# A change to a kernel

A Trainium2 kernel in raw Bass. Each change is traced through the code before it is run; then its result is given, and at the end why.

## The inputs

The reference program's inputs, by name, type and shape:

~~~text
x: float32 [4, 256, 256]
ctx_512: float32 [4, 256, 64]
g_xattn: float32 [1]
g_ffn: float32 [1]
L0_xattn_W0: float32 [8, 64, 32]
L0_xattn_a_self0: float32 [8, 32]
L0_xattn_a_neigh0: float32 [8, 32]
L0_xattn_b0: float32 [8, 32]
L0_xattn_W1: float32 [8, 256, 32]
L0_xattn_a_self1: float32 [8, 32]
L0_xattn_a_neigh1: float32 [8, 32]
L0_xattn_b1: float32 [8, 32]
L0_ffn_Wg1: float32 [8, 256]
L0_ffn_Wg2: float32 [8, 8]
L0_ffn_Wup: float32 [8, 128, 256]
L0_ffn_bup: float32 [8, 128]
L0_ffn_Wdown: float32 [8, 256, 128]
L0_ffn_bdown: float32 [8, 256]
~~~

## The kernel

This version passes the check below. Parts that the changes do not touch are left out, as marked.

~~~python
from contextlib import ExitStack
import numpy as np
import concourse.bass as bass
from concourse import mybir
ALU = mybir.AluOpType
ACT = mybir.ActivationFunctionType
AX = mybir.AxisListType
F32 = mybir.dt.float32
F32R = mybir.dt.float32r
BF16 = mybir.dt.bfloat16
I32 = mybir.dt.int32
U32 = mybir.dt.uint32
P = 128
B, N, D = 4, 256, 256
FIN = 64
H, FO = 8, 32
E, HE = 8, 128
T = B * N
NT = T // P
C = N // P
# ... lines 21 to 25 left out
HID_SLOTS = 4
# ... lines 27 to 35 left out
def build(nc, x, ctx_t, w0, small, w1, bias_2, b0_r, b1_r, wup, wdown, bdown_2, check_w, avec, out):
    with ExitStack() as stack:
        def sb(name, shape, dt=F32):
            return stack.enter_context(nc.sbuf_tensor(name, shape, dt))
        def sem(name):
            return stack.enter_context(nc.semaphore(name))
        x_sb = sb("x_sb", [P, NT, D])
# ... lines 43 to 48 left out
        gates = sb("gates", [P, 2])
# ... lines 50 to 53 left out
        wdown_sb = sb("wdown_sb", [P, E, D])
        bdown_sb = sb("bdown_sb", [P, D])
# ... lines 56 to 58 left out
        wdown_hi, wdown_lo = sb("wdown_hi", [P, E, D], F32R), sb("wdown_lo", [P, E, D], F32R)
        bdown_parts = sb("bdown_parts", [P, D], F32R)
# ... lines 61 to 63 left out
        ident_bf = sb("ident_bf", [P, P], BF16)
        ones = sb("ones", [P, P])
        ones_r = sb("ones_r", [P, N], F32R)
        pick = sb("pick", [P, E, P], F32R)
        expert_no = sb("expert_no", [P, E])
# ... lines 69 to 78 stand in the diff
        peaks = sb("peaks", [P, P])
        peak_max = sb("peak_max", [P, 1])
# ... lines 81 to 98 left out
        xn = sb("xn", [P, NT, D])
        xt_hi, xt_lo = sb("xt_hi", [P, B, C, N], F32R), sb("xt_lo", [P, B, C, N], F32R)
# ... lines 101 to 105 left out
        lidx = sb("lidx", [P, NT, 8], U32)
# ... lines 107 to 115 left out
        score_t = sb("score_t", [P, B, N], F32R)
        act_sb = sb("act_sb", [P, SILU_SLOTS, N])
        hid = sb("hid", [P, 2, N])
        hid_hi, hid_lo = sb("hid_hi", [P, HID_SLOTS, N], F32R), sb("hid_lo", [P, HID_SLOTS, N], F32R)
        out_sb = sb("out_sb", [P, NT, D])
        pick_f = out_sb[:, 0:E * P // D, :].rearrange("k a (b n) -> k (a b) n", n=P)
        def slots(t):
            flat = t.rearrange("p b c n -> p (b c n)") if len(t.shape) == 4 else t.rearrange("p a b -> p (a b)")
            return [flat[:, k * C * N:(k + 1) * C * N].rearrange("p (c n) -> p c n", c=C) for k in range(4)]
        gz, gexp, pr, alpha_t = slots(elu_exp[:])
# ... lines 126 to 137 left out
        nmax = sb("nmax", [P, C])
        psum_p = sb("psum_p", [P, C])
# ... lines 140 to 146 stand in the diff
            sem(n) for n in ("ctx_ld", "ctx2_ld", "w0_ld", "small_ld", "w1_ld", "bias_ld", "wup_ld", "wdown_ld", "bdown_ld", "check_ld"))
        warm_rdy, warm_mm = sem("warm_rdy"), sem("warm_mm")
        raw_zero, ident_bf_rdy, ident_rdy, pick_raw, pick_rdy, consts_rdy, ones_r_rdy, gates_rdy, bias_zero, bdown_zero, score_zero, ctx_ones = (
            sem(n) for n in ("raw_zero", "ident_bf_rdy", "ident_rdy", "pick_raw", "pick_rdy", "consts_rdy", "ones_r_rdy",
                             "gates_rdy", "bias_zero", "bdown_zero", "score_zero", "ctx_ones"))
        wup_hi_rdy, wup_lo_rdy = sem("wup_hi_rdy"), sem("wup_lo_rdy")
# ... lines 153 to 161 stand in the diff
        peaks_part, peaks_rdy, peaks_mm, peak_max_rdy, peak_diag_rdy, peaks_all_mm, peaks_all_rdy = (
            sem(n) for n in ("peaks_part", "peaks_rdy", "peaks_mm", "peak_max_rdy", "peak_diag_rdy", "peaks_all_mm",
                             "peaks_all_rdy"))
        check_step, xsq_rdy, flag_step, good_rdy, good_mm, flag_rdy = (
            sem(n) for n in ("check_step", "xsq_rdy", "flag_step", "good_rdy", "good_mm", "flag_rdy"))
        stat_rdy, mv_rdy, veps_rdy, rstd_rdy, shift_rdy, xn_rdy, xn2_rdy, xt_mm, xt_hi_rdy, xt_lo_rdy = (
            sem(n) for n in ("stat_rdy", "mv_rdy", "veps_rdy", "rstd_rdy", "shift_rdy", "xn_rdy", "xn2_rdy", "xt_mm",
                             "xt_hi_rdy", "xt_lo_rdy"))
        gate_mm, gate_in_rdy, gate_h_rdy, logit_step, ldiff_rdy, lidx_rdy, lth_rdy, score_step, first_step, score_rdy, score_mm, score_t_rdy = (
            sem(n) for n in ("gate_mm", "gate_in_rdy", "gate_h_rdy", "logit_step", "ldiff_rdy", "lidx_rdy", "lth_rdy",
                             "score_step", "first_step", "score_rdy", "score_mm", "score_t_rdy"))
        up_mm, pick_mm, silu_rdy, hid_rdy, hid_hi_rdy, hid_lo_rdy, down_mm, first_half_mm, out_rdy, stored = (
            sem(n) for n in ("up_mm", "pick_mm", "silu_rdy", "hid_rdy", "hid_hi_rdy", "hid_lo_rdy", "down_mm", "first_half_mm", "out_rdy",
                             "stored"))
        g_bc_ld, g_graph_ld, g_stat, g_mv, g_vec, g_sqrt, g_feat_mm, g_feat, g_diag, g_row_mm, g_max, g_exp = (
            sem(n) for n in ("g_bc_ld", "g_graph_ld", "g_stat", "g_mv", "g_vec", "g_sqrt", "g_feat_mm", "g_feat", "g_diag",
                             "g_row_mm", "g_max", "g_exp"))
        g_alpha, g_alpha_mm, g_alpha_t, g_out_mm, g_z, g_neg, g_zexp, g_h, g_h_mm, g_h_t, g_xa = (
            sem(n) for n in ("g_alpha", "g_alpha_mm", "g_alpha_t", "g_out_mm", "g_z", "g_neg", "g_zexp", "g_h", "g_h_mm",
# ... lines 181 to 188 left out
        def pair(b):
            return slice(C * b, C * b + C)
        def act_out(n):
# ... lines 192 to 199 stand in the diff
            return slice(q * EQ * HE, (q + 1) * EQ * HE), slice(q * EQ, (q + 1) * EQ)
        def on_general(eng, body):
# ... lines 202 to 209 left out
        def _(sp):
            def load_x(b):
                sp.dma_start(x_sb[:, pair(b), :], x[b].rearrange("(c p) d -> p c d", p=P)).then_inc(x_in[b], 16)
            sp.dma_start(w0_sb[:], w0).then_inc(w0_ld, 16)
            load_x(0)
            sp.dma_start(w1_sb[:], w1).then_inc(w1_ld, 16)
            load_x(1)
            sp.wait_ge(bias_zero, 1)
            sp.dma_start(bias_sb[0:33:32, :], bias_2).then_inc(bias_ld, 16)
            load_x(2)
            sp.dma_start(small_sb[:], small).then_inc(small_ld, 16)
            load_x(3)
            sp.dma_start(wup_sb[:], wup).then_inc(wup_ld, 16)
            sp.dma_start(wdown_sb[:], wdown).then_inc(wdown_ld, 16)
            sp.wait_ge(bdown_zero, 1)
            sp.dma_start(bdown_sb[0:2 * E, :], bdown_2).then_inc(bdown_ld, 16)
# ... lines 226 to 231 stand in the diff
                    sp.dma_start(out[b].rearrange("(c p) d -> p c d", p=P), out_sb[:, pair(b), :]).then_inc(stored, 16)
                for t in range(C):
                    sp.wait_ge(out_rdy, NT * (run + 1) - C + t + 1)
                    sp.dma_start(out[B - 1, t * P:(t + 1) * P, :], out_sb[:, NT - C + t, :]).then_inc(stored, 16)
                sp.wait_ge(stored, 16 * (B - 1 + C) * (run + 1))
            store(0)
            def general():
                sp.dma_start(b_bc[:, 0, :], b0_r.broadcast_to([P, H * FO])).then_inc(g_bc_ld, 16)
                sp.dma_start(b_bc[:, 1, :], b1_r.broadcast_to([P, H * FO])).then_inc(g_bc_ld, 16)
                for k in range(4):
                    sp.dma_start(a_bc[k][:, 0, :], avec[k].rearrange("h o -> (h o)").rearrange("(a n) -> a n", a=1)
                                 .broadcast_to([P, H * FO])).then_inc(g_bc_ld, 16)
                with sp.Fori(0, B) as b:
                    sp.wait_ge(g_xa, b + 1)
                    sp.dma_start(ctxt_b, ctx_t[:, bass.ds(b * N, N)]).then_inc(g_graph_ld, 16)
                store(1)
            on_general(sp, general)
        def row_power(pool, run, b):
            nb = run * B + b
            pool.wait_ge(veps_rdy, 2 * nb + 2)
            nc.gpsimd.tensor_tensor(rstd[:, pair(b)], veps[:, pair(b)], powers[:, 0:C], ALU.pow).then_inc(rstd_rdy, 1)
            pool.wait_ge(rstd_rdy, nb + 1)
            nc.gpsimd.tensor_tensor(shift[:, pair(b)], nmean[:, pair(b)], rstd[:, pair(b)], ALU.mult).then_inc(shift_rdy, 1)
        def scores(pool, run, b):
            nb = run * B + b
            r = pair(b)
# ... lines 258 to 264 left out
            pool.wait_ge(lidx_rdy, C * (nb + 1))
            link(nc.gpsimd.tensor_copy(lidx_f[:, r, 0:2], lidx[:, r, 0:2]))
            pool.wait_ge(lth_rdy, nb + 1)
            link(nc.gpsimd.tensor_scalar(prob[:, 0, r], lth[:, r], 0.5, 0.5, ALU.mult, ALU.add), False)
            link(nc.gpsimd.tensor_scalar(prob[:, 1, r], lth[:, r], -0.5, 0.5, ALU.mult, ALU.add))
            for k in range(2):
                for t in range(C * b, C * b + C):
                    link(nc.gpsimd.tensor_scalar(hit[:, k, t, :], expert_no[:], lidx_f[:, t, k:k + 1], prob[:, k, t:t + 1],
                                                 ALU.is_equal, ALU.mult), k == 1 and t == C * b + C - 1)
# ... lines 274 to 277 left out
            if nb == 1:
# ... lines 279 to 286 left out
        def _(pool):
            nc.gpsimd.memset(ident_bf[:], 0.0).then_inc(raw_zero, 1)
# ... lines 289 to 291 left out
            nc.gpsimd.affine_select(out=ident_bf[:], in_=ident_bf[:], compare_op=ALU.not_equal, fill=1.0, base=0,
                                    pattern=[[-1, P]], channel_multiplier=1).then_inc(ident_bf_rdy, 1)
# ... lines 294 to 302 left out
                           allow_small_or_imprecise_dtypes=True).then_inc(consts_rdy, 1)
            nc.gpsimd.memset(ones[:], 1.0).then_inc(consts_rdy, 1)
# ... lines 305 to 319 stand in the diff
                nc.gpsimd.tensor_tensor(wup_lo[:, :, cols], wup_sb[:, :, cols], wup_hi[:, :, cols].bitcast(F32),
                                        ALU.subtract).then_inc(wup_lo_rdy, 1)
            def wdown_part(q):
                _, es = quarter(q)
# ... lines 324 to 336 stand in the diff
            pool.wait_ge(bdown_ld, 32)
            nc.gpsimd.tensor_copy(bdown_parts[:], bdown_sb[:]).then_inc(bdown_hi_rdy, 1)
            pool.wait_ge(bdown_hi_rdy, 1)
            nc.gpsimd.tensor_tensor(bdown_parts[32:KS, :], bdown_sb[32:KS, :], bdown_parts[32:KS, :].bitcast(F32),
                                    ALU.subtract).then_inc(bdown_rdy, 1)
            pool.wait_ge(bdown_rdy, 1)
            wdown_part(2)
            wdown_part(3)
# ... lines 345 to 369 left out
            def check_rows():
                pool.wait_ge(xsq_rdy, NT)
                ts(rms[:], xsq[:], 1.0 / D, EPS, ALU.mult, ALU.add)
                tt(rms[:], rms[:], powers[:, NT:2 * NT], ALU.pow)
                tt(lead[:], top[:, :, 0], top[:, :, 1], ALU.subtract)
                ts(size[:], top[:, :, 0], -1.0, 0.0, ALU.mult, ALU.max)
# ... lines 376 to 393 left out
        def act_xt(act, run, b):
            act.wait_ge(xt_mm, run * B + b + 1)
            nc.scalar.copy(xt_hi[:, b, :, :], both(XT)).then_inc(xt_hi_rdy, 1)
# ... lines 397 to 401 left out
        def act_gate(act, run, b):
            act.wait_ge(gate_in_rdy, run * B + b + 1)
            nc.scalar.activation(gate_h[:, pair(b), :], gate_in[:, pair(b), :], ACT.Tanh).then_inc(gate_h_rdy, 1)
        def act_diff(act, run, b):
            act.wait_ge(ldiff_rdy, run * B + b + 1)
            nc.scalar.activation(lth[:, pair(b)], ldiff[:, pair(b)], ACT.Tanh, scale=0.5).then_inc(lth_rdy, 1)
        def act_silu(act, run, k):
# ... lines 409 to 412 left out
            nc.scalar.activation(act_out(n), bank[:, UP[n % 2], 0:N], ACT.Silu,
                                 bias=bup_sb[:, k % E:k % E + 1]).then_inc(silu_rdy, 1)
        def act_hid(act, run, k):
# ... lines 416 to 419 left out
            nc.scalar.copy(hid_hi[:, n % HID_SLOTS, :], hid[:, n % 2, :]).then_inc(hid_hi_rdy, 1)
        def act_experts(act, run, extra):
            for i in range(STEPS + PICK_LAG):
                b, e = i // E, i % E
                if i < STEPS:
                    act_silu(act, run, i)
                    if b >= 1 and e == 2:
                        act_gate(act, run, b)
                    if b >= 1 and e == 3:
                        act_diff(act, run, b)
                if i >= PICK_LAG:
                    act_hid(act, run, i - PICK_LAG)
                if e == 2 and b + 1 < B:
                    act_norm(act, run, b + 1, range(C))
                if e == 4 and b + 1 < B:
                    act_xt(act, run, b + 1)
                for step in extra.get(i, ()):
                    step()
                if run == 0 and 12 <= i < 12 + NT:
                    t = i - 12
                    nc.scalar.activation(out_sq(t), x_sb[:, t, :], ACT.Square, accum_out=xsq[:, t:t + 1]).then_inc(xsq_rdy, 1)
# ... lines 441 to 443 left out
        def _(act):
            act.dma_start(ctx_sb[0:FIN, 0:N], ctx_t[:, 0:N]).then_inc(ctx_ld, 16)
            act.dma_start(ctx_sb[0:FIN, N:T], ctx_t[:, N:T]).then_inc(ctx2_ld, 16)
            nc.scalar.preload_act_table(ACT.Exp)
# ... lines 448 to 459 stand in the diff
            def exp0(b):
                act.wait_ge(neg0_rdy, b + 1)
                nc.scalar.activation(elu_exp[:, b, :, :], elu_exp[:, b, :, :], ACT.Exp, scale=-1.0).then_inc(exp0_rdy, 1)
            def minus1(b):
                act.wait_ge(feat1_mm, b + 1)
                nc.scalar.activation(elu_exp[:, b, :, :], both(FEAT1[b]), ACT.Relu, scale=-1.0).then_inc(neg1_rdy, 1)
            def exp1(b):
                act.wait_ge(neg1_rdy, b + 1)
                nc.scalar.activation(elu_exp[:, b, :, :], elu_exp[:, b, :, :], ACT.Exp, scale=-1.0).then_inc(exp1_rdy, 1)
            def wdown_part(q):
                _, es = quarter(q)
                act.wait_ge(wdown_ld, 16)
                nc.scalar.copy(wdown_hi[:, es, :], wdown_sb[:, es, :]).then_inc(wdown_hi_rdy, 1)
            def wup_part(q):
                cols, _ = quarter(q)
                act.wait_ge(wup_ld, 16)
                nc.scalar.copy(wup_hi[:, :, cols], wup_sb[:, :, cols]).then_inc(wup_hi_rdy, 1)
            minus0(0)
            exp0(0)
# ... lines 479 to 501 stand in the diff
            exp1(2)
            act_gate(act, 0, 0)
            minus1(3)
            act_diff(act, 0, 0)
# ... lines 506 to 512 stand in the diff
                    act.wait_ge(g_vec, b * VEC_GRAPH + 1)
                    nc.scalar.activation(grstd[:], gve[:], ACT.Sqrt).then_inc(g_sqrt, 1)
                    for l in range(2):
                        act.wait_ge(g_feat_mm, b * 2 + (l + 1))
                        nc.scalar.copy(feat, bank[:, 0, :]).then_inc(g_feat, 1)
                        with act.Fori(0, H) as h:
                            turn = b * (2 * H) + h + (l * H + 1)
                            act.wait_ge(g_max, turn)
# ... lines 521 to 523 left out
                            act.wait_ge(g_alpha_mm, turn)
                            nc.scalar.copy(alpha_t, bank[:, 2, :]).then_inc(g_alpha_t, 1)
# ... lines 526 to 529 left out
                        if l == 0:
                            act.wait_ge(g_h_mm, b + 1)
                            nc.scalar.copy(gh_t, bank[:, 4, :]).then_inc(g_h_t, 1)
# ... lines 533 to 536 left out
                act_experts(act, 1, {})
            on_general(act, general)
        def pe_xt(pe, run, b):
# ... lines 540 to 546 stand in the diff
            pe.wait_ge(xn2_rdy, run * (NT - 1) + C * (b + 1) - 1)
            for c in range(C):
                for t in range(C):
                    mm = nc.tensor.transpose(both(XT)[:, c, t * P:(t + 1) * P], xn[:, C * b + t, c * P:(c + 1) * P], ident[:])
            mm.then_inc(xt_mm, 1)
        def pe_gate(pe, run, b):
            nb = run * B + b
            if nb == 0:
                pe.wait_ge(wg1_lo_rdy, 1)
            else:
                pe.wait_ge(score_t_rdy, nb)
            pe.wait_ge(xt_lo_rdy, nb + 1)
            for t in range(C):
                dst = bank[:, ROUTE, t * 2 * E:(t + 1) * 2 * E]
                for c in range(C):
                    nc.tensor.matmul(dst, xt_hi[:, b, c, t * P:(t + 1) * P], wg1_parts[:, c, :], start=(c == 0), stop=False)
                    mm = nc.tensor.matmul(dst, xt_lo[:, b, c, t * P:(t + 1) * P], wg1_parts[:, c, :],
                                          start=False, stop=(c == C - 1))
            mm.then_inc(gate_mm, 1)
        def pe_score(pe, run, b):
            pe.wait_ge(score_rdy, 2 * (run * B + b + 1))
            for t in range(C):
                mm = nc.tensor.transpose(bank[:, ROUTE, t * P:(t + 1) * P],
                                         score_parts[:, C * b + t, :, :].rearrange("p a e -> p (a e)"), ident[:])
            mm.then_inc(score_mm, 1)
        def pe_peaks_turn(pe):
            pe.wait_ge(peaks_rdy, 1)
            pe.wait_ge(gate_in_rdy, 3)
            nc.tensor.transpose(bank[:, ROUTE, CHECK_COL:CHECK_COL + P], peaks[:], ident[:]).then_inc(peaks_mm, 1)
        def pe_peaks_spread(pe):
            pe.wait_ge(peak_diag_rdy, 1)
            nc.tensor.matmul(bank[:, ROUTE, CHECK_COL:CHECK_COL + 8], ones[:], peak_diag[:, 0:8],
                             start=True, stop=True).then_inc(peaks_all_mm, 1)
        def pe_good_count(pe):
            pe.wait_ge(good_rdy, 1)
            pe.wait_ge(score_t_rdy, B)
            nc.tensor.matmul(bank[:, ROUTE, CHECK_COL:CHECK_COL + NT], ones[:], good[:],
                             start=True, stop=True).then_inc(good_mm, 1)
        def pe_up(pe, run, k):
            n = run * STEPS + k
            b, e = k // E, k % E
            cols = slice(e * HE, (e + 1) * HE)
            if n >= 2:
                pe.wait_ge(silu_rdy, n - 1)
            else:
                pe.wait_ge(xa_rdy, n + 1)
# ... lines 593 to 596 left out
            dst = bank[:, UP[n % 2], 0:N]
            for c in range(C):
                nc.tensor.matmul(dst, wup_hi[:, c, cols], xt_hi[:, b, c, :], start=(c == 0), stop=False)
                nc.tensor.matmul(dst, wup_lo[:, c, cols], xt_hi[:, b, c, :], start=False, stop=False)
            if e == 0:
                pe.wait_ge(xt_lo_rdy, run * B + b + 1)
            for c in range(C):
                mm = nc.tensor.matmul(dst, wup_hi[:, c, cols], xt_lo[:, b, c, :], start=False, stop=(c == C - 1))
            mm.then_inc(up_mm, 1)
        def pe_pick(pe, run, k):
            n = run * STEPS + k
            b, e = k // E, k % E
            if e == 0:
# ... lines 610 to 619 stand in the diff
        def pe_down(pe, run, k):
            n = run * STEPS + k
            b, e = k // E, k % E
            nb = run * B + b
            if n == 0:
                pe.wait_ge(bdown_rdy, 1)
# ... lines 626 to 632 stand in the diff
            pe.wait_ge(hid_lo_rdy, n + 1)
            if e == 0 and b == B - 1:
                pe.wait_ge(silu_rdy, (run + 1) * STEPS - 1)
            for t in range(C):
                dst = down_sums(b, t)
                part = slice(t * P, (t + 1) * P)
                if e == 0:
                    nc.tensor.matmul(dst, score_t[:, b, part], bdown_parts[:], start=(t == 0 or b == B - 1), stop=False,
                                     skip_group_check=True)
                nc.tensor.matmul(dst, hid_hi[:, n % HID_SLOTS, part], wdown_hi[:, e, :], start=False, stop=False, skip_group_check=True)
                nc.tensor.matmul(dst, hid_hi[:, n % HID_SLOTS, part], wdown_lo[:, e, :], start=False, stop=False, skip_group_check=True)
                mm = nc.tensor.matmul(dst, hid_lo[:, n % HID_SLOTS, part], wdown_hi[:, e, :], start=False,
                                      stop=(e == E - 1), skip_group_check=True)
                if k == STEPS - 1 and t == 0:
                    mm.then_inc(first_half_mm, 1)
            mm.then_inc(down_mm, 1)
        def pe_experts(pe, run, extra):
            for i in range(STEPS + DOWN_LAG):
                b, e = i // E, i % E
                if i < STEPS:
                    pe_up(pe, run, i)
                if PICK_LAG <= i < STEPS + PICK_LAG:
                    pe_pick(pe, run, i - PICK_LAG)
                for step in extra.get(i, ()):
                    step()
                if e == 0 and 1 <= b < B:
                    pe_gate(pe, run, b)
                if i >= DOWN_LAG:
                    pe_down(pe, run, i - DOWN_LAG)
                if e == 4 and b + 1 < B:
                    pe_xt(pe, run, b + 1)
                if b < B and e == SCORE_PLACE[b]:
                    if run == 0 and b == 2:
                        pe.wait_ge(peaks_all_rdy, 1)
                    pe_score(pe, run, b)
                if run == 0 and i == 2 * E + 2:
                    pe_peaks_turn(pe)
                if run == 0 and i == 2 * E + 4:
                    pe_peaks_spread(pe)
                if run == 0 and i == STEPS + 5:
# ... lines 673 to 704 stand in the diff
                if b == 0:
                    pe.wait_ge(w0_ld, 16)
# ... lines 707 to 710 left out
                for c in range(C):
                    mm = nc.tensor.matmul(both(FEAT0[b])[:, c, :], w0_sb[:, c * P:(c + 1) * P], ctx_sb[:, b * N:(b + 1) * N],
                                          start=True, stop=True)
                mm.then_inc(feat0_mm, 1)
            def feat1(b, t):
# ... lines 716 to 723 stand in the diff
                if (b, t) == (0, 0):
                    pe.wait_ge(ones_r_rdy, 1)
                    pe.wait_ge(bias_rdy, 1)
# ... lines 727 to 750 stand in the diff
            mm.then_inc(warm_mm, 1)
# ... lines 752 to 779 stand in the diff
                        if l == 0:
                            pe.wait_ge(g_graph_ld, b * 16 + 16)
                        else:
                            pe.wait_ge(g_h_t, b + 1)
                        for j in range(C):
                            dst = bank[:, 0, j * D:(j + 1) * D]
                            if l == 0:
                                mm = nc.tensor.matmul(dst, ctxt_b[:, j * P:(j + 1) * P], w0_sb[0:FIN, :], start=True, stop=True)
                            else:
                                for c in range(C):
                                    mm = nc.tensor.matmul(dst, gh_t[:, c, j * P:(j + 1) * P], w1_sb[:, c, :],
                                                          start=(c == 0), stop=(c == C - 1))
                        mm.then_inc(g_feat_mm, 1)
                        with pe.Fori(0, H) as h:
                            turn = b * (2 * H) + h + (l * H + 1)
                            pe.wait_ge(g_diag, turn)
                            for j in range(C):
                                mm = nc.tensor.matmul(bank[:, 1, j * P:(j + 1) * P], ones[:], diag[:, j, :],
                                                      start=True, stop=True)
                            mm.then_inc(g_row_mm, 1)
                            pe.wait_ge(g_alpha, turn * 2)
                            for i in range(C):
                                for j in range(C):
                                    mm = nc.tensor.transpose(bank[:, 2, j * N + i * P:j * N + (i + 1) * P],
                                                             alpha[:, i, j * P:(j + 1) * P], ident[:])
                            mm.then_inc(g_alpha_mm, 1)
                            pe.wait_ge(g_alpha_t, turn)
                            for i in range(C):
                                for j in range(C):
                                    mm = nc.tensor.matmul(bank[:, 3, bass.ds(h * FO + i * D, FO)],
                                                          alpha_t[:, j, i * P:(i + 1) * P],
                                                          feat[:, j, bass.ds(h * FO, FO)],
                                                          start=(j == 0), stop=(j == C - 1))
                            mm.then_inc(g_out_mm, 1)
                        if l == 0:
                            pe.wait_ge(g_h, b * 2 + 1)
                            for i in range(C):
                                for c in range(C):
                                    mm = nc.tensor.transpose(bank[:, 4, c * N + i * P:c * N + (i + 1) * P],
                                                             gh[:, i, c * P:(c + 1) * P], ident[:])
                            mm.then_inc(g_h_mm, 1)
# ... lines 821 to 824 left out
        def dve_stats(dve, run, b):
            for t in range(C * b, C * b + C):
                if run == 0:
                    dve.wait_ge(xa_rdy, t + 1)
                nc.vector.bn_stats(stat[:, t, :], xa[:, t, :]).then_inc(stat_rdy, 1)
            for t in range(C * b, C * b + C):
                dve.wait_ge(stat_rdy, NT * run + t + 1)
                nc.vector.bn_aggr(mv[:, t, :], stat[:, t, :]).then_inc(mv_rdy, 1)
            dve.wait_ge(mv_rdy, C * (run * B + b + 1))
            nc.vector.tensor_scalar(veps[:, pair(b)], mv[:, pair(b), 1], EPS, None, ALU.add).then_inc(veps_rdy, 1)
            nc.vector.tensor_scalar(nmean[:, pair(b)], mv[:, pair(b), 0], -1.0, None, ALU.mult).then_inc(veps_rdy, 1)
# ... lines 836 to 839 left out
        def dve_xt(dve, run, b):
            dve.wait_ge(xt_hi_rdy, run * B + b + 1)
            nc.vector.tensor_tensor(xt_lo[:, b, :, :], both(XT), xt_hi[:, b, :, :].bitcast(F32), ALU.subtract).then_inc(xt_lo_rdy, 1)
# ... lines 843 to 847 left out
        def dve_logits(dve, run, b):
            nb = run * B + b
# ... lines 850 to 856 left out
            dve.wait_ge(gate_h_rdy, nb + 1)
# ... lines 858 to 864 left out
            for t in range(C * b, C * b + C):
                nc.vector.max_index(lidx[:, t, :], ltop[:, t, :], logits[:, t, :]).then_inc(lidx_rdy, 1)
# ... lines 867 to 898 left out
        def dve_scores(dve, run, b):
            dve.wait_ge(score_mm, run * B + b + 1)
            nc.vector.tensor_copy(score_t[:, b, :], bank[:, ROUTE, 0:N]).then_inc(score_t_rdy, 1)
# ... lines 902 to 917 left out
        def dve_finish(dve, run, b):
# ... lines 919 to 924 left out
            for t in range(C):
                if (b, t) == (B - 1, 1):
                    dve.wait_ge(down_mm, (run + 1) * STEPS)
                nc.vector.scalar_tensor_tensor(out=out_sb[:, C * b + t, :], in0=down_sums(b, t),
                                               scalar=gates[:, 1:2], in1=xa[:, C * b + t, :],
                                               op0=ALU.mult, op1=ALU.add).then_inc(out_rdy, 1)
        def dve_experts(dve, run, extra):
            for i in range(STEPS + PICK_LAG + 1):
                b, e = i // E, i % E
                if PICK_LAG <= i < STEPS + PICK_LAG:
                    dve_weigh(dve, run, i - PICK_LAG)
                if i > PICK_LAG:
                    dve_weigh_lo(dve, run, i - PICK_LAG - 1)
                if e == 1 and 1 <= b < B:
                    dve_gate_sum(dve, run, b)
                if e == 2 and 1 <= b < B:
                    dve_logits(dve, run, b)
                for step in extra.get(i, ()):
                    step()
                if e == 4 and b >= 2:
                    dve_finish(dve, run, b - 2)
                if b + 1 < B and e == (5 if b else 1):
                    dve_xt(dve, run, b + 1)
                if b < B and e == SCORE_PLACE[b]:
                    dve_scores(dve, run, b)
            dve_finish(dve, run, B - 1)
        @block.vector
        def _(dve):
# ... lines 953 to 958 left out
            nc.vector.memset(peaks[:], 0.0).then_inc(peaks_part, 1)
            def rows_top(b):
# ... lines 961 to 974 stand in the diff
                                               in1=both(FEAT0[b]), op0=ALU.add, op1=ALU.max).then_inc(h1_rdy, 1)
            def elu1(b):
                dve.wait_ge(exp1_rdy, b + 1)
                nc.vector.scalar_tensor_tensor(out=elu_exp[:, b, :, :], in0=elu_exp[:, b, :, :], scalar=-1.0,
                                               in1=both(FEAT1[b]), op0=ALU.add, op1=ALU.max).then_inc(z_rdy, 1)
            def gated(b):
# ... lines 981 to 1013 stand in the diff
            dve.wait_ge(wg1_hi_rdy, 1)
            nc.vector.tensor_tensor(wg1_parts[:, :, E:2 * E], wg1_sb, wg1_parts[:, :, 0:E].bitcast(F32),
# ... lines 1016 to 1029 stand in the diff
                dve.wait_ge(check_ld, 32)
                dve.wait_ge(peaks_part, 1)
                nc.vector.tensor_reduce(peaks[0:FIN, 0:1], ctx_sb[0:FIN, :], AX.X, ALU.max, apply_absolute_value=True).then_inc(peaks_part, 1)
# ... lines 1033 to 1039 left out
            def check_peak_max():
                dve.wait_ge(peaks_mm, 1)
                nc.vector.tensor_reduce(peak_max[:], bank[:, ROUTE, CHECK_COL:CHECK_COL + P], AX.X, ALU.max
# ... lines 1043 to 1045 left out
            def check_peaks_all():
                dve.wait_ge(peaks_all_mm, 1)
                nc.vector.tensor_copy(peaks_all[:], bank[:, ROUTE, CHECK_COL:CHECK_COL + 8]).then_inc(peaks_all_rdy, 1)
            def check_flag():
                dve.wait_ge(good_mm, 1)
                nc.vector.tensor_reduce(flag_f[:], bank[:, ROUTE, CHECK_COL:CHECK_COL + NT], AX.X, ALU.min).then_inc(flag_step, 1)
                dve.wait_ge(flag_step, 1)
# ... lines 1053 to 1060 stand in the diff
                for t in range(NT):
                    nc.vector.bn_stats(xstat[:, t, :], x_sb[:, t, :]).then_inc(g_stat, 1)
# ... lines 1063 to 1066 left out
                with dve.Fori(0, B) as b:
# ... lines 1068 to 1071 left out
                    link(nc.vector.tensor_scalar(gve[:], xmv[:, bass.ds(b * C, C), 1], EPS, None, ALU.add), g0 + 1)
                    dve.wait_ge(g_sqrt, b + 1)
                    link(nc.vector.reciprocal(grstd[:], grstd[:]), g0 + 2)
                    for c in range(C):
                        rows = x_sb[:, bass.ds(b * C + c, 1), :].rearrange("p a n -> p (a n)")
                        link(nc.vector.tensor_scalar(mask[:, c, :], rows, xmv[:, bass.ds(b * C + c, 1), 0],
# ... lines 1078 to 1081 left out
                    for l in range(2):
# ... lines 1083 to 1092 left out
                        with dve.Fori(0, H) as h:
                            turn = b * (2 * H) + h + (l * H + 1)
# ... lines 1095 to 1099 left out
                            dve.wait_ge(g_row_mm, turn)
# ... lines 1101 to 1107 left out
                            dve.wait_ge(g_exp, turn * 2)
# ... lines 1109 to 1173 left out
    args.append(nc.dram_tensor(_OUT[0], _OUT[1], F32, kind="ExternalOutput").ap())
# ... lines 1175 to 1180 left out
~~~

## The check

Each version is built for the chip and then run in the instruction-level simulator with its race detector on. The run must end, and the outputs must be finite and agree with the reference within bounds. A version can fail by a data race, a semaphore race, a deadlock, NaN or inf, wrong values, a read of memory that it has not written, or a refusal by the build. The simulator fills memory that was never written with NaN and refuses most reads of bytes that still belong to an earlier tile.

## Change 1, to the kernel above

~~~diff
--- before.py
+++ after.py
@@ -69,10 +69,14 @@
         warm_in = sb("warm_in", [P, N], F32R)
         powers = sb("powers", [P, 2 * NT])
         top = sb("top", [P, NT, 8])
-        onehot = sb("onehot", [P, NT, N], BF16)
-        onehot_t = sb("onehot_t", [P, B, C, N], BF16)
+        onehot = sb("onehot", [P, C, N], BF16)
+        onehot_t = sb("onehot_t", [P, C, N], BF16)
         source = sb("source", [P, C, N])
-        source_next = sb("source_next", [P, B - 1, C, N])
+        leader = sb("leader", [P, NT, 8], U32)
+        leader2 = sb("leader2", [P, NT, 1], U32)
+        rows = sb("rows", [P, B - 1, C, N])
+        leader_hbm = [nc.dram_tensor(f"leader_hbm{b}", [N, 1], U32) for b in range(1, B)]
+        z_hbm = [nc.dram_tensor(f"z_hbm{b}", [N, D], F32) for b in range(1, B)]
         elu_exp = sb("elu_exp", [P, B, C, N])
         h1 = sb("h1", [P, B, C, N])
         xa = sb("xa", [P, NT, D])
@@ -140,7 +144,7 @@
         rsum = sb("rsum", [P, C])
         bank = stack.enter_context(nc.psum_tensor("bank", [P, 8, 512], F32))
         CHECK_COL = C * P
-        TURN, TWICE, FEAT0, FEAT1, GATHER = (2, 2, 2, 7), (0, 0, 6, 7), (6, 7, 4, 6), (1, 3, 1, 3), ((4, 5), (1, 1), (6, 6), (7, 7))
+        TURN, TWICE, FEAT0, FEAT1, GATHER = 2, 0, (6, 7, 4, 6), (1, 3, 7, 6), (4, 5)
         XT, ROUTE, UP, PICK, DOWN = 0, 2, (4, 5), (1, 3), (6, 7)
         x_in = [sem(f"x_in{b}") for b in range(B)]
         ctx_ld, ctx2_ld, w0_ld, small_ld, w1_ld, bias_ld, wup_ld, wdown_ld, bdown_ld, check_ld = (
@@ -153,9 +157,11 @@
         wdown_hi_rdy, wdown_lo_rdy, bdown_hi_rdy, bdown_rdy, wg1_hi_rdy, wg1_lo_rdy, bias_hi_rdy, bias_rdy = (
             sem(n) for n in ("wdown_hi_rdy", "wdown_lo_rdy", "bdown_hi_rdy", "bdown_rdy", "wg1_hi_rdy", "wg1_lo_rdy",
                              "bias_hi_rdy", "bias_rdy"))
-        top_rdy, onehot_rdy, onehot2_rdy, turn_mm, onehot_t_rdy, onehot_t2_rdy, twice_mm, source0_rdy, source_rdy = (
-            sem(n) for n in ("top_rdy", "onehot_rdy", "onehot2_rdy", "turn_mm", "onehot_t_rdy", "onehot_t2_rdy", "twice_mm",
-                             "source0_rdy", "source_rdy"))
+        top_rdy, onehot_rdy, turn_mm, onehot_t_rdy, twice_mm, source_rdy = (
+            sem(n) for n in ("top_rdy", "onehot_rdy", "turn_mm", "onehot_t_rdy", "twice_mm", "source_rdy"))
+        leader_rdy = sem("leader_rdy")
+        leader_st, leader2_ld, z_st, rows_ld = ([sem(f"{n}{b}") for b in range(1, B)]
+                                                for n in ("leader_st", "leader2_ld", "z_st", "rows_ld"))
         feat0_mm, neg0_rdy, exp0_rdy, h1_rdy = (sem(n) for n in ("feat0_mm", "neg0_rdy", "exp0_rdy", "h1_rdy"))
         feat1_mm, neg1_rdy, exp1_rdy, z_rdy, gather_mm, xa_rdy = (
             sem(n) for n in ("feat1_mm", "neg1_rdy", "exp1_rdy", "z_rdy", "gather_mm", "xa_rdy"))
@@ -192,8 +198,8 @@
             return act_sb[:, n % SILU_SLOTS, :]
         def down_sums(b, t):
             return bank[:, UP[0], 0:D] if (b, t) == (B - 1, 1) else bank[:, DOWN[b % 2], t * D:(t + 1) * D]
-        def turned_bank(b):
-            return bank[:, TURN[b], 0:N].bitcast(BF16).rearrange("p (c n) -> p c n", c=C)
+        def turned_bank():
+            return bank[:, TURN, 0:N].bitcast(BF16).rearrange("p (c n) -> p c n", c=C)
         def both(k):
             return bank[:, k, :].rearrange("p (c n) -> p c n", c=C)
         def quarter(q):
@@ -226,6 +232,12 @@
             sp.dma_start(bdown_sb[32:KS, :], bdown_2).then_inc(bdown_ld, 16)
             sp.dma_start(check_sb[:], check_w).then_inc(check_ld, 16)
             sp.dma_start(a_sb[:], avec.rearrange("k h o -> h k o")).then_inc(check_ld, 16)
+            for b in range(1, B):
+                sp.wait_ge(leader_rdy, C * b)
+                sp.dma_start(leader_hbm[b - 1][:].rearrange("(c p) a -> p c a", p=P), leader[:, pair(b), 0:1]).then_inc(leader_st[b - 1], 16)
+            for b in range(1, B):
+                sp.wait_ge(z_rdy, b + 1)
+                sp.dma_start(z_hbm[b - 1][:].rearrange("(c p) d -> p c d", p=P), elu_exp[:, b, :, :]).then_inc(z_st[b - 1], 16)
             def store(run):
                 for b in range(B - 1):
                     sp.wait_ge(out_rdy, NT * run + C * (b + 1))
@@ -305,15 +317,19 @@
             nc.gpsimd.memset(powers[:, 0:NT], -0.5).then_inc(consts_rdy, 1)
             nc.gpsimd.memset(powers[:, NT:2 * NT], 0.5).then_inc(consts_rdy, 1)
             pool.wait_ge(consts_rdy, 4)
-            def rows_onehot(b):
+            def leaders(b):
+                pool.wait_ge(leader_st[b - 1], 16)
                 for t in range(C * b, C * b + C):
-                    pool.wait_ge(top_rdy, t + 1)
-                    nc.gpsimd.tensor_scalar(onehot[:, t, :], x_sb[:, t, :], top[:, t, 0:1], None,
-                                            ALU.is_equal).then_inc(onehot2_rdy, 1)
+                    nc.gpsimd.indirect_dma_start(leader2[:, t, :], None, leader_hbm[b - 1][:],
+                                                 bass.IndirectOffsetOnAxis(leader[:, t, 0:1], 0)).then_inc(leader2_ld[b - 1], 16)
+            def fetch(b):
+                pool.wait_ge(leader2_ld[b - 1], 16 * C)
+                pool.wait_ge(z_st[b - 1], 16)
+                for t in range(C):
+                    nc.gpsimd.indirect_dma_start(rows[:, b - 1, t, :], None, z_hbm[b - 1][:],
+                                                 bass.IndirectOffsetOnAxis(leader2[:, C * b + t, :], 0)).then_inc(rows_ld[b - 1], 16)
             pool.wait_ge(pick_raw, 2)
             nc.gpsimd.tensor_copy(pick[:], pick_f).then_inc(pick_rdy, 1)
-            rows_onehot(1)
-            rows_onehot(2)
             def wup_part(q):
                 cols, _ = quarter(q)
                 pool.wait_ge(wup_hi_rdy, q + 1)
@@ -324,13 +340,18 @@
                 pool.wait_ge(wdown_hi_rdy, q + 1)
                 nc.gpsimd.tensor_tensor(wdown_lo[:, es, :], wdown_sb[:, es, :], wdown_hi[:, es, :].bitcast(F32),
                                         ALU.subtract).then_inc(wdown_lo_rdy, 1)
+            leaders(1)
             wup_part(0)
+            leaders(2)
             row_power(pool, 0, 0)
-            rows_onehot(3)
+            leaders(3)
             wup_part(1)
+            fetch(1)
             wup_part(2)
+            fetch(2)
+            wup_part(3)
             row_power(pool, 0, 1)
-            wup_part(3)
+            fetch(3)
             wdown_part(0)
             wdown_part(1)
             row_power(pool, 0, 2)
@@ -448,12 +469,9 @@
             def bias_part():
                 act.wait_ge(bias_ld, 16)
                 nc.scalar.copy(bias_parts[:], bias_sb[:]).then_inc(bias_hi_rdy, 1)
-            def turned(b):
-                act.wait_ge(turn_mm, b + 1)
-                nc.scalar.copy(onehot_t[:, b, :, :], turned_bank(b)).then_inc(onehot_t_rdy, 1)
-            def source_copy(b):
-                act.wait_ge(twice_mm, b + 1)
-                nc.scalar.copy(source_next[:, b - 1, :, :], both(TWICE[b])).then_inc(source_rdy, 1)
+            def turned():
+                act.wait_ge(turn_mm, 1)
+                nc.scalar.copy(onehot_t[:], turned_bank()).then_inc(onehot_t_rdy, 1)
             def minus0(b):
                 act.wait_ge(feat0_mm, b + 1)
                 nc.scalar.activation(elu_exp[:, b, :, :], both(FEAT0[b]), ACT.Relu, scale=-1.0).then_inc(neg0_rdy, 1)
@@ -479,23 +497,20 @@
             bias_part()
             minus0(1)
             exp0(1)
-            turned(0)
+            turned()
             minus0(2)
             exp0(2)
             minus1(0)
             exp1(0)
-            turned(1)
             minus0(3)
             exp0(3)
             act.wait_ge(small_ld, 16)
             nc.scalar.activation(gates[:], small_sb[:, PK_GATE:PK_BUP], ACT.Tanh).then_inc(gates_rdy, 1)
             wup_part(0)
             wup_part(1)
-            source_copy(1)
             minus1(1)
             act_norm(act, 0, 0, (1,))
             exp1(1)
-            source_copy(2)
             act_xt(act, 0, 0)
             wup_part(2)
             minus1(2)
@@ -506,7 +521,7 @@
             exp1(3)
             nc.scalar.preload_act_table(ACT.Silu)
             wup_part(3)
-            act_experts(act, 0, {0: [lambda: source_copy(3)], 1: [lambda: wdown_part(0)],
+            act_experts(act, 0, {1: [lambda: wdown_part(0)],
                                  3: [lambda: wdown_part(1)], 5: [lambda: wdown_part(2)], 7: [lambda: wdown_part(3)]})
             def general():
                 with act.Fori(0, B) as b:
@@ -540,7 +555,6 @@
             nb = run * B + b
             if nb == 0:
                 pe.wait_ge(ident_rdy, 1)
-                pe.wait_ge(source_rdy, 1)
             else:
                 pe.wait_ge(xt_lo_rdy, nb)
             pe.wait_ge(xn_rdy, run + 1)
@@ -610,10 +624,8 @@
                 pe.wait_ge(score_t_rdy, run * B + b + 1)
             if n == 0:
                 pe.wait_ge(pick_rdy, 1)
-            if n == 0:
-                pe.wait_ge(xa_rdy, 2 * C)
             if n == 1:
-                pe.wait_ge(z_rdy, B)
+                pe.wait_ge(z_rdy, 2)
             if n >= 2:
                 pe.wait_ge(hid_rdy, n - 1)
             nc.tensor.matmul(bank[:, PICK[n % 2], 0:N], pick[:, e, :], score_t[:, b, :], start=True, stop=True).then_inc(pick_mm, 1)
@@ -626,7 +638,7 @@
             if n < E and n % EQ == 0:
                 pe.wait_ge(wdown_lo_rdy, n // EQ + 1)
             if e == 0 and nb < 2:
-                pe.wait_ge(xa_rdy, C * (3 + nb))
+                pe.wait_ge(z_rdy, B - nb)
             if e == 0 and nb >= 2:
                 pe.wait_ge(out_rdy, (nb - 1) * C)
             pe.wait_ge(hid_hi_rdy, n + 1)
@@ -673,32 +685,19 @@
                     pe_good_count(pe)
         @block.tensor
         def _(pe):
-            def turn(b):
-                if b == 0:
-                    pe.wait_ge(ident_bf_rdy, 1)
-                elif b < 3:
-                    pe.wait_ge(onehot_t_rdy, b)
-                if b == 0:
-                    pe.wait_ge(onehot_rdy, C)
-                else:
-                    pe.wait_ge(onehot2_rdy, C * b)
+            def turn():
+                pe.wait_ge(ident_bf_rdy, 1)
+                pe.wait_ge(onehot_rdy, C)
                 for i in range(C):
                     for j in range(C):
-                        mm = nc.tensor.transpose(turned_bank(b)[:, j, i * P:(i + 1) * P],
-                                                 onehot[:, C * b + i, j * P:(j + 1) * P], ident_bf[:])
+                        mm = nc.tensor.transpose(turned_bank()[:, j, i * P:(i + 1) * P],
+                                                 onehot[:, i, j * P:(j + 1) * P], ident_bf[:])
                 mm.then_inc(turn_mm, 1)
-            def twice_part(b):
-                if b == 1:
-                    pe.wait_ge(source0_rdy, 1)
-                if b == 2:
-                    pe.wait_ge(h1_rdy, B)
-                if b < 2:
-                    pe.wait_ge(onehot_t_rdy, b + 1)
-                else:
-                    pe.wait_ge(onehot_t2_rdy, b - 1)
+            def twice():
+                pe.wait_ge(onehot_t_rdy, 1)
                 for j in range(C):
                     for k in range(C):
-                        mm = nc.tensor.matmul(both(TWICE[b])[:, j, :], onehot[:, C * b + k, j * P:(j + 1) * P], onehot_t[:, b, k, :],
+                        mm = nc.tensor.matmul(both(TWICE)[:, j, :], onehot[:, k, j * P:(j + 1) * P], onehot_t[:, k, :],
                                               start=(k == 0), stop=(k == C - 1))
                 mm.then_inc(twice_mm, 1)
             def feat0(b):
@@ -716,8 +715,6 @@
                 if (b, t) == (0, 0):
                     pe.wait_ge(w1_ld, 16)
                 pe.wait_ge(h1_rdy, b + 1)
-                if b >= 2:
-                    pe.wait_ge(z_rdy, b - 1)
                 dst = bank[:, FEAT1[b], t * D:(t + 1) * D]
                 for c in range(C):
                     nc.tensor.matmul(dst, h1[:, b, c, t * P:(t + 1) * P], w1_sb[:, c, :], start=(c == 0), stop=False)
@@ -727,24 +724,15 @@
                 mm = nc.tensor.matmul(dst, ones_r[:, 0:P], bias_parts[:], start=False, stop=True)
                 if t == C - 1:
                     mm.then_inc(feat1_mm, 1)
-            def gather(b):
-                if b == 0:
-                    pe.wait_ge(h1_rdy, 3)
-                if b == 1:
-                    pe.wait_ge(z_rdy, 3)
-                if b == 0:
-                    pe.wait_ge(source0_rdy, 1)
-                else:
-                    pe.wait_ge(source_rdy, b)
-                pe.wait_ge(z_rdy, b + 1)
+            def gather():
+                pe.wait_ge(h1_rdy, 3)
+                pe.wait_ge(source_rdy, 1)
+                pe.wait_ge(z_rdy, 1)
                 for t in range(C):
-                    dst = bank[:, GATHER[b][t], t * D:(t + 1) * D]
-                    rows = slice(t * P, (t + 1) * P)
+                    dst = bank[:, GATHER[t], t * D:(t + 1) * D]
                     for j in range(C):
-                        hot = source[:, j, rows] if b == 0 else source_next[:, b - 1, j, rows]
-                        mm = nc.tensor.matmul(dst, hot, elu_exp[:, b, j, :], start=(j == 0), stop=(j == C - 1))
-                    if b == 0 or t == C - 1:
-                        mm.then_inc(gather_mm, 1)
+                        mm = nc.tensor.matmul(dst, source[:, j, t * P:(t + 1) * P], elu_exp[:, 0, j, :], start=(j == 0), stop=(j == C - 1))
+                    mm.then_inc(gather_mm, 1)
             pe.wait_ge(warm_rdy, 1)
             for _ in range(WARM_MMS):
                 mm = nc.tensor.matmul(bank[:, FEAT1[1], 0:N], warm_in[:, 0:P], warm_in[:], start=True, stop=True)
@@ -752,28 +740,21 @@
             feat0(0)
             feat0(1)
             feat0(2)
-            turn(0)
+            turn()
             feat1(0, 0)
             feat1(0, 1)
-            twice_part(0)
+            twice()
             feat0(3)
-            turn(1)
             feat1(1, 0)
-            gather(0)
-            twice_part(1)
+            gather()
             feat1(1, 1)
-            turn(2)
             feat1(2, 0)
-            twice_part(2)
+            feat1(2, 1)
             pe_xt(pe, 0, 0)
-            feat1(2, 1)
-            turn(3)
             feat1(3, 0)
             pe_gate(pe, 0, 0)
             feat1(3, 1)
-            twice_part(3)
-            gather(1)
-            pe_experts(pe, 0, {1: [lambda: gather(2)], 4: [lambda: gather(3)]})
+            pe_experts(pe, 0, {})
             def general():
                 with pe.Fori(0, B) as b:
                     for l in range(2):
@@ -961,14 +942,15 @@
                 dve.wait_ge(x_in[b], 16)
                 for t in range(C * b, C * b + C):
                     nc.vector.max(top[:, t, :], x_sb[:, t, :]).then_inc(top_rdy, 1)
-            def rows_onehot(b):
-                for t in range(C * b, C * b + C):
+            def rows_onehot():
+                for t in range(C):
                     dve.wait_ge(top_rdy, t + 1)
                     nc.vector.tensor_scalar(onehot[:, t, :], x_sb[:, t, :], top[:, t, 0:1], None,
                                             ALU.is_equal).then_inc(onehot_rdy, 1)
-            def turned(b):
-                dve.wait_ge(turn_mm, b + 1)
-                nc.vector.tensor_copy(onehot_t[:, b, :, :], turned_bank(b)).then_inc(onehot_t2_rdy, 1)
+            def rows_leader(b):
+                for t in range(C * b, C * b + C):
+                    dve.wait_ge(top_rdy, t + 1)
+                    nc.vector.max_index(leader[:, t, :], top[:, t, :], x_sb[:, t, :]).then_inc(leader_rdy, 1)
             def elu0(b):
                 dve.wait_ge(exp0_rdy, b + 1)
                 nc.vector.scalar_tensor_tensor(out=h1[:, b, :, :], in0=elu_exp[:, b, :, :], scalar=-1.0,
@@ -981,33 +963,35 @@
                 if b == 0:
                     dve.wait_ge(gates_rdy, 1)
                 if b > 0:
-                    dve.wait_ge(gather_mm, C + b)
-                    nc.vector.scalar_tensor_tensor(out=xa[:, pair(b), :], in0=both(GATHER[b][0]), scalar=gates[:, 0:1],
+                    dve.wait_ge(rows_ld[b - 1], 16 * C)
+                    nc.vector.scalar_tensor_tensor(out=xa[:, pair(b), :], in0=rows[:, b - 1, :, :], scalar=gates[:, 0:1],
                                                    in1=x_sb[:, pair(b), :], op0=ALU.mult, op1=ALU.add).then_inc(xa_rdy, C)
                     return
                 for t in range(C):
                     dve.wait_ge(gather_mm, t + 1)
-                    nc.vector.scalar_tensor_tensor(out=xa[:, C * b + t, :], in0=bank[:, GATHER[b][t], t * D:(t + 1) * D],
-                                                   scalar=gates[:, 0:1], in1=x_sb[:, C * b + t, :],
+                    nc.vector.scalar_tensor_tensor(out=xa[:, t, :], in0=bank[:, GATHER[t], t * D:(t + 1) * D],
+                                                   scalar=gates[:, 0:1], in1=x_sb[:, t, :],
                                                    op0=ALU.mult, op1=ALU.add).then_inc(xa_rdy, 1)
             rows_top(0)
-            rows_onehot(0)
+            rows_onehot()
             dve.wait_ge(bias_hi_rdy, 1)
             nc.vector.tensor_tensor(bias_parts[32:33, :], bias_sb[32:33, :], bias_parts[32:33, :].bitcast(F32),
                                     ALU.subtract).then_inc(bias_rdy, 1)
             elu0(0)
             rows_top(1)
+            rows_leader(1)
             elu0(1)
             rows_top(2)
             elu0(2)
             dve.wait_ge(twice_mm, 1)
-            nc.vector.tensor_copy(source[:], both(TWICE[0])).then_inc(source0_rdy, 1)
+            nc.vector.tensor_copy(source[:], both(TWICE)).then_inc(source_rdy, 1)
             elu1(0)
+            rows_leader(2)
+            elu0(3)
             rows_top(3)
-            elu0(3)
             gated(0)
             dve_stats(dve, 0, 0)
-            turned(2)
+            rows_leader(3)
             dve_norm(dve, 0)
             dve.wait_ge(small_ld, 16)
             nc.vector.tensor_copy(wg1_parts[:, :, 0:E], wg1_sb).then_inc(wg1_hi_rdy, 1)
@@ -1016,14 +1000,11 @@
                                     ALU.subtract).then_inc(wg1_lo_rdy, 1)
             elu1(1)
             dve_xt(dve, 0, 0)
-            turned(3)
             elu1(2)
             dve_gate_sum(dve, 0, 0)
             dve_logits(dve, 0, 0)
             dve_route(dve, 0)
             elu1(3)
-            gated(1)
-            dve_stats(dve, 0, 1)
             def check_peaks():
                 w0t = check_sb[:, 0:C * FIN].rearrange("p (c k) -> p c k", c=C)
                 w1t = check_sb[:, C * FIN:].rearrange("p (c k) -> p c k", c=C)
@@ -1053,8 +1034,9 @@
                 nc.vector.tensor_scalar(flag_f[:], flag_f[:], float(P), None, ALU.is_lt).then_inc(flag_step, 1)
                 dve.wait_ge(flag_step, 2)
                 nc.vector.tensor_copy(flag[:], flag_f[:]).then_inc(flag_rdy, 1)
-            dve_experts(dve, 0, {0: [lambda: gated(2), lambda: dve_stats(dve, 0, 2)],
-                                 5: [lambda: gated(3), lambda: dve_stats(dve, 0, 3)], 13: [check_peaks],
+            dve_experts(dve, 0, {0: [lambda: gated(1), lambda: dve_stats(dve, 0, 1)],
+                                 4: [lambda: gated(2), lambda: dve_stats(dve, 0, 2)],
+                                 7: [lambda: gated(3), lambda: dve_stats(dve, 0, 3)], 13: [check_peaks],
                                  2 * E + 3: [check_peak_max], 2 * E + 5: [check_peaks_all], STEPS + 6: [check_flag]})
             def general():
                 nc.vector.memset(nmax[:], 0.0).then_inc(g_xa, 1)
~~~

### Trace

1. Hunks in order.
- Buffers: `onehot`, `onehot_t` shrink to one graph; `source_next` goes; `leader`, `leader2`, `rows`, DRAM `leader_hbm`, `z_hbm` arrive.
- Banks: TURN 2, TWICE 0, FEAT1 (1,3,7,6), GATHER (4,5).
- Semaphores: `leader_rdy`, and per graph `leader_st`, `leader2_ld`, `z_st`, `rows_ld`; three old ones removed.
- SP: three leader stores, three z stores.
- Pool: `leaders(b)`, `fetch(b)` among `wup_part` and `row_power`.
- ACT: `turned(1)` and `source_copy` removed.
- PE: waits in `pe_xt`, `pe_pick`, `pe_down` and `feat1` changed; only graph 0 is turned, squared and gathered.
- DVE: `rows_leader`; `gated(1..3)` read `rows`, in expert steps 0, 4, 7.

2. Space. Saved: 6144 bytes (`source_next`), 3072 (`onehot`), 3072 (`onehot_t`). Added: 256, 32, 6144. The total falls.

3. Meaning. Old TWICE is the sum over k of onehot[k,j]·onehot[i,k], so it is one at j = leader(leader(i)). The new path stores `leader[:, pair(b), 0:1]` by `(c p) a -> p c a`, reads `leader_hbm[b-1]` at leader[i], then `z_hbm` at that result. Row c*P+p sits at partition p, chunk c, on both stores, and `rows[:, b - 1, t, :]` uses `leader2[:, C*b+t, :]`. Indices lie in 0..255 because D = N = 256. The rows agree. `max_index` takes 8 maxima and a U32 output, the form already used for `lidx`. No printed line names ties; a tie would give the old path two ones, so the new path is no worse.

4. Leader chain. DVE adds 1 per t: graph 1 reaches 2, graph 2 reaches 4, graph 3 reaches 6; SP waits C*b = 2, 4, 6. The increments come from DVE instructions in order. Pool waits `leader_st[b-1]` 16 before reading HBM and the SBUF offsets, both behind DVE's `leader_rdy`. `leader2_ld[b-1]` gets 2×16 and is waited at 32, the full total. The Trainium skill's DMA page warns that partial sums on a shared semaphore prove nothing; here only the total is used. `rows_ld` is likewise 32. Both close.

5. z chain. SP waits `z_rdy` b+1; `elu1` runs 0,1,2,3 on DVE, so 2, 3, 4 match graphs 1, 2, 3. `fetch` waits `z_st[b-1]` 16. Could elu_exp be overwritten while SP's DMA reads it? The printed writers of elu_exp for graph b all precede `elu1(b)`; the general path comes after the experts, behind `rows_ld`. Ordered.

6. PSUM bank 7: FEAT0[1], then FEAT1[2], then DOWN[1]. `feat1(2,0)` waits `h1_rdy` 3, above the 2 for `elu0(1)`. `pe_down` with nb=1 waits `z_rdy` 3, so `elu1(2)` has read it. Bank 6: FEAT0[0], FEAT0[3], FEAT1[3], DOWN[0]. `feat1(3,0)` waits `h1_rdy` 4; `pe_down` nb=0 waits `z_rdy` 4. The guard for `feat0(3)` over FEAT0[0] is the wait of `feat1(0, 0)` for `h1_rdy` 1, earlier on PE, and the pairing is unchanged. ACT's reads precede each DVE `elu` through neg and exp.

7. Banks 0 to 5. Bank 0: `pe_xt` lost its `source_rdy` wait, but `gather()` earlier on PE waits `source_rdy` 1, after DVE's copy. Bank 1: `pe_pick` n=0 lost its wait for graph 1's gather, which no longer exists; the last tenant is FEAT1[0], read before `z_rdy` 1, which `gather` waited. Bank 3: n=1 waits `z_rdy` 2 for FEAT1[1]. Bank 2: `twice()` waits `onehot_t_rdy` 1 before any `pe_gate`. Bank 4: `gather` waits `h1_rdy` 3, covering FEAT0[2]. `pe_up` n=0 and n=1 wait `xa_rdy` 1 and 2 for banks 4 and 5. The removed `z_rdy` wait in `feat1` served banks 1 and 3 being reused; it is not needed now.

8. Prologue cycle check. Pool reaches `leaders(2)` before `row_power(0)`: does that hold up something DVE needs for `rows_leader(2)`? `rows_leader(2)` follows `elu1(0)`, which needs ACT `exp1(0)` and `twice`, neither needing Pool's powers. SP passes its loads first; the producers of `bias_zero` and `bdown_zero` are not shown and unchanged. `leaders(3)` comes after `row_power(0)`, and `rows_leader(3)` sits before `dve_norm(0)`; no loop. DVE `elu0(3)` needs ACT `exp0(3)`, which needs `feat0(3)`, which follows `twice` on PE. `gated(0)` needs `gather`, needing `h1_rdy` 3 and `z_rdy` 1, both earlier on DVE.

9. Middle. Pool `wup_part(1)` needs ACT, which has done it before `minus1(1)`. `fetch(1)` needs `elu1(1)`, which needs ACT past `act_norm` of graph 0, fed by `row_power(0)`, already issued. `fetch(2)` needs `elu1(2)`: PE has `feat1(2,1)` before `pe_xt`, so ACT `minus1(2)` is reachable. `wup_part(3)` needs ACT before the experts. `exp1(3)` needs `feat1(3,1)`, after `pe_gate(0)`, fed by `dve_xt(0)`, before `elu1(3)` on DVE. No loop.

10. Experts. DVE step 0: `gated(1)` waits `rows_ld[0]` 32, from `fetch(1)`, which sits before `row_power(0,1)` on Pool. `row_power(0,1)` waits `veps_rdy` 4 from that step. ACT step 2 then normalises graph 1, PE transposes at step 4, ACT step 4 copies, and DVE step 1 `dve_xt` passes. DVE step 4 gives `gated(2)` and `veps_rdy` 6; Pool meanwhile has `fetch(3)` (needs `z_rdy` 4, done) and `wdown_part(0)`, `(1)`, fed by ACT steps 1 and 3. `row_power(0,2)` passes; ACT needs it only at step 10. `gated(3)` at step 7 gives `veps_rdy` 8; ACT needs graph 3 at step 18. The left-out Pool order after `wdown_part(3)` is not changed.

11. Values. `xa_rdy` goes 1, 2, then +2 thrice: 4, 6, 8; `dve_stats` waits t+1, at most 8. `gather_mm` ends at 2, waited at 1 and 2. The name `rows` is reassigned only inside DVE `general`, local to it.

12. Legality. Indirect DMA is on Pool, as the Trainium skill's DMA page places it, with one offset per partition. The leader store has a last dimension of one 4-byte element at a 32-byte step; it makes small descriptors, slow but few. Whether the builder objects is not shown. `gated(b)` reads three SBUF operands from partition 0, the same quadrant.

13. Weighing. Every new access has its wait, banks are handed over in order, and the engine orders have no printed cycle. The riskiest access is Pool's read of `z_hbm`, closed by `pool.wait_ge(z_st[b - 1], 16)` behind `sp.wait_ge(z_rdy, b + 1)`. The residual risk is a build refusal of the one-element store. The forecast is a pass.

Verdict before the run: it passes the check (chance of passing: 80 in 100).

### Result

The version was refused by the build.

~~~text
ValueError: Your last dimension for leader_hbm1 ap.ap=[[1, 128], [128, 2]] isn't contiguous! This results in O(n) DMAs for 1 element each. Fix or silence with `dma_start(..., allow_slow_non_contiguous=True)` or `with nc.allow_non_contiguous_dma(reason=...)`, which add [1, 1] padding
  line 1160, in kernel: build(nc, *args)
  line 215, in build: @block.sync
  line 237, in _: sp.dma_start(leader_hbm[b - 1][:].rearrange("(c p) a -> p c a", p=P), leader[:, pair(b), 0:1]).then_inc(leader_st[b - 1], 16)
~~~

## Trying a fix

Step 12 names it: with `a` of size 1 dropped, the `leader_hbm1` side is [[1, 128], [128, 2]], last step 128, refused at line 237. A repair can supply a contiguous last dimension; storing and gathering whole eight-wide `leader` rows does so for all three graphs.

~~~diff
--- before.py
+++ after.py
@@ -74,7 +74,7 @@
         source = sb("source", [P, C, N])
         leader = sb("leader", [P, NT, 8], U32)
-        leader2 = sb("leader2", [P, NT, 1], U32)
+        leader2 = sb("leader2", [P, NT, 8], U32)
         rows = sb("rows", [P, B - 1, C, N])
-        leader_hbm = [nc.dram_tensor(f"leader_hbm{b}", [N, 1], U32) for b in range(1, B)]
+        leader_hbm = [nc.dram_tensor(f"leader_hbm{b}", [N, 8], U32) for b in range(1, B)]
         z_hbm = [nc.dram_tensor(f"z_hbm{b}", [N, D], F32) for b in range(1, B)]
         elu_exp = sb("elu_exp", [P, B, C, N])
@@ -235,5 +235,5 @@
             for b in range(1, B):
                 sp.wait_ge(leader_rdy, C * b)
-                sp.dma_start(leader_hbm[b - 1][:].rearrange("(c p) a -> p c a", p=P), leader[:, pair(b), 0:1]).then_inc(leader_st[b - 1], 16)
+                sp.dma_start(leader_hbm[b - 1][:].rearrange("(c p) a -> p c a", p=P), leader[:, pair(b), :]).then_inc(leader_st[b - 1], 16)
             for b in range(1, B):
                 sp.wait_ge(z_rdy, b + 1)
@@ -328,5 +328,5 @@
                 for t in range(C):
                     nc.gpsimd.indirect_dma_start(rows[:, b - 1, t, :], None, z_hbm[b - 1][:],
-                                                 bass.IndirectOffsetOnAxis(leader2[:, C * b + t, :], 0)).then_inc(rows_ld[b - 1], 16)
+                                                 bass.IndirectOffsetOnAxis(leader2[:, C * b + t, 0:1], 0)).then_inc(rows_ld[b - 1], 16)
             pool.wait_ge(pick_raw, 2)
             nc.gpsimd.tensor_copy(pick[:], pick_f).then_inc(pick_rdy, 1)
~~~

The DRAM side becomes [[8, 128], [1024, 2], [1, 8]], whose last dimension has step 1. `max_index` writes all eight columns before `leader_rdy`, and column 0 still gives one offset per partition. `leader2` grows by 224 bytes per partition, well inside the saving; no wait or count changes. The blocks after SP had not been built, so the indirect loads may still be refused, or a race may show; a pass remains likelier. Chance of passing: 69 in 100.

The patched version failed with a data race.

~~~text
RaceCondition: Serialization hazard (Pool instruction with Q7 core 2 reading SBUF partitions 32-47 then Pool instruction with Q7 core 0 reading SBUF partitions 32-47): the earlier instruction completes at semaphore $156 >= 32 and engine Pool has only waited for $156 >= 0 when the current instruction issues; two Q7 cores both reading, or both writing, the same 16 SBUF partitions at the same time can corrupt data and hang the Pool engine (seen on trn2 hardware). Make the Pool engine wait for the earlier instruction's completion before it issues the current one.
Earlier instruction:
[cut]
~~~

### A second try, on top of the first

The refusal is gone; the first patch held and now a hazard of the change that the refusal hid shows. The cores are counted from the start partition, so core 0 on partitions 32-47 fits the subtract on `bdown_parts[32:KS, :]`, the only printed Pool instruction starting there. The earlier instruction starts at 0; its text is cut. Its $156 reaches 32 and Pool never waited on it. That fits the second row gather of a `fetch(b)`, which reads `leader2` and brings `rows_ld` to 2 × 16; `leader2_ld` is waited at 32. The graph cannot be told. `bdown_hi_rdy` covers the copy, not the gathers. Pool must wait for all three gathers before the subtract; waiting there leaves the rest of Pool's order alone.

~~~diff
--- before.py
+++ after.py
@@ -359,4 +359,6 @@
             nc.gpsimd.tensor_copy(bdown_parts[:], bdown_sb[:]).then_inc(bdown_hi_rdy, 1)
             pool.wait_ge(bdown_hi_rdy, 1)
+            for ld in rows_ld:
+                pool.wait_ge(ld, 16 * C)
             nc.gpsimd.tensor_tensor(bdown_parts[32:KS, :], bdown_sb[32:KS, :], bdown_parts[32:KS, :].bitcast(F32),
                                     ALU.subtract).then_inc(bdown_rdy, 1)
~~~

Each `rows_ld` ends at 32, so the waits cover every gather, and the `leader2_ld` gathers were already waited in `fetch`. All three fetches are issued earlier on Pool and need nothing that follows the new waits, so no cycle arises. After the subtract Pool waits `bdown_rdy`. What remains is a left-out Pool instruction with another start partition, or a later fault in the reordered experts; neither is visible, so a pass is likelier. Chance of passing: 77 in 100.

The patched version passed the check.

The pass confirms that the wide rows are accepted and that the added waits clear the hazard; the patched version was not run on a chip. The patch cures both faults. The try spoke of three gathers; there are six, two for each graph, on three semaphores. It also said that Pool must wait for all of them there and that the graph cannot be told, but the printed order narrows this. Ahead of the subtract, `row_power(pool, 0, 1)` and `row_power(pool, 0, 2)` wait for `veps_rdy` 4 and 6, which DVE raises after `gated(1)` and `gated(2)` have waited for `rows_ld` of graphs 1 and 2. So only the gathers of graph 3 were unordered, and by that order the wait on the last `rows_ld` would do; no run tested it alone. Pool gives up the overlap of graph 3's row gathers with the `bdown_parts` subtract and everything behind it.

## Why change 1 failed

For this store the builder wants, by default, step 1 in the last dimension that is left once size-1 dimensions are dropped; the rule comes from its message. The Trainium skill's DMA page gives the reason: a strided last dimension lowers to one descriptor per element. Before the change no leaders went through DRAM, so no such pattern arose.

The second rule comes from the race message. Two Q7 cores must not both read, or both write, the same 16 partitions at once, and Pool's order alone does not keep them apart. Cores are counted from the operand's start partition, so a Pool instruction starting at partition 32 needs a wait or an explicit drain that covers the completion of earlier ones starting at 0 in which a different core reads, or writes, the same 16 partitions too, indirect DMAs included. The wait by DVE in `gated(3)` did not order graph 3's gathers before the subtract: it stands in DVE step 7, and nothing that Pool waits for ahead of the subtract comes after it. Before the change `rows_onehot` on Pool was ordinary compute and no row gather was in flight there; `bdown_hi_rdy` ordered the copy ahead of the subtract.

On a chip. The build refuses this version, so no program exists and nothing reaches a chip.

The trace in hindsight. The forecast was wrong. Step 12 reached the right store but stopped at "Whether the builder objects is not shown", and step 13 kept a build refusal only as residual risk. Step 12 described the SBUF side, "one 4-byte element at a 32-byte step", and never wrote out the DRAM pattern, although `[N, 1]` and the rearrangement were printed.

Step 13's "Every new access has its wait" was wrong too. Step 4 closed `rows_ld` by its total, which holds for DVE's read of `rows`, but no step asked what Pool itself had waited for before the `bdown_parts[32:KS, :]` subtract. Step 10 followed Pool as far as `row_power(0,2)` and then spoke only of the left-out order after `wdown_part(3)`; it passed over the printed subtract between them, which the new gathers now stood ahead of. The byte counts of step 2 and the semaphore counts of steps 4 and 11 hold on recount. The patched version passed with the bank orders of steps 6 and 7 as they were.

To carry over. When a change adds a DMA through a DRAM tensor whose last dimension is 1, or slices one column of a wider tile, write out the [step, count] list of both sides with size-1 dimensions dropped. Check that the last remaining step is 1, because this builder can refuse the DMA by default if it is not. When a change adds indirect DMAs on Pool, find each later Pool instruction with another start partition in which a different core would read, or write, the same 16 partitions. Check that Pool has first waited for their completion, on their own semaphore, on a count that another engine raises only after it has waited for them, or by an explicit drain.
